# A change to a kernel

A Trainium2 kernel in raw Bass. Each change is traced through the code before it is run; then its result is given, and at the end why.

## The inputs

From the reference program:

~~~python
kernel_name = 'mk_hybrid_d1_jaxref_r8_64bb93'
~~~

The reference program's inputs, by name, type and shape:

~~~text
L0_attn_a_x: float32 [8, 512, 128]
L0_attn_a_Wq: float32 [128, 128]
L0_attn_a_Wk: float32 [128, 128]
L0_attn_a_Wv: float32 [128, 128]
L0_attn_a_Wb: float32 [16, 128]
L0_attn_a_Wo: float32 [128, 128]
L0_attn_a_conv_q: float32 [128, 4]
L0_attn_a_conv_k: float32 [128, 4]
L0_attn_a_conv_v: float32 [128, 4]
L0_attn_a_o_norm_w: float32 [8]
L0_attn_b_Wq: float32 [128, 128]
L0_attn_b_Wk: float32 [128, 128]
L0_attn_b_Wv: float32 [128, 128]
L0_attn_b_Wo: float32 [128, 128]
L0_attn_b_bo: float32 [128]
L0_ffn_Wg: float32 [128, 8]
L0_ffn_W1: float32 [8, 128, 256]
L0_ffn_W2: float32 [8, 256, 128]
~~~

## The kernel

This version passes the check below. Parts that the changes do not touch are left out, as marked.

~~~python
from contextlib import ExitStack
import concourse.bass as bass
from concourse import mybir
F32 = mybir.dt.float32
F32R = mybir.dt.float32r
I32 = mybir.dt.int32
ALU = mybir.AluOpType
ACT = mybir.ActivationFunctionType
AX_X = mybir.AxisListType.X
B, L, D = 8, 512, 128
H, HD = 16, 8
KC = 4
E, FF = 8, 256
EV = E // 2
CH = 64
NCH = L // CH
NT = B * CH
J = NT // 128
BS = 4
NB = CH // BS
O_GROUPS = ((0, 6), (6, 12), (12, NB))
PAIRS = BS * (BS - 1) // 2
FC = FF // 128
HV = HD + 1
# ... lines 25 to 42 left out
def bc(ap, axis, n):
    ap = ap.unsqueeze(axis)
    shape = list(ap.shape)
    shape[axis] = n
    return ap.to_broadcast(shape)
def build(nc, d, out):
    with ExitStack() as ctx:
# ... lines 50 to 55 left out
        causal = sb("causal", [128, CH])
        state_mask = sb("state_mask", [128, H, HV])
# ... lines 58 to 67 left out
        bo_rows = sb("bo_rows", [128, D])
        wg = sb("wg", [128, E])
        w1_h = sb("w1_h", [128, E, FF], F32R)
        w1_l = sb("w1_l", [128, E, FF], F32R)
        w2 = sb("w2", [128, E, FC, D])
        eps_ln = sb("eps_ln", [128, 1])
        eps_on = sb("eps_on", [128, 1])
        eps_l2 = sb("eps_l2", [128, 1])
        neg_l2 = sb("neg_l2", [128, 1])
        one_col = sb("one_col", [128, 1])
        x_in = sb("x_in", [128, J, D])
        bn6 = sb("bn6", [128, J, 6])
        mv = sb("mv", [128, J, 2])
        rstd = sb("rstd", [128, J])
        xn = sb("xn", [128, J, D])
        neg_mean = sb("neg_mean", [128, J])
        square_sum = sb("square_sum", [128, J])
        neg_meanf = sb("neg_meanf", [128, J])
        square_sumf = sb("square_sumf", [128, J])
        xnT_h = sb("xnT_h", [128, B, KC - 1 + CH], F32R)
        xnT_l = sb("xnT_l", [128, B, KC - 1 + CH], F32R)
        sig = sb("sig", [128, 3, NT])
        qkv = sb("qkv", [128, 3, NT])
        beta_T = sb("beta_T", [H, NT])
        squares = sb("squares", [128, J, D])
        sq = sig[:, 0:2]
        rqk = sb("rqk", [128, 2, NT])
        pin = sb("pin", [128, 2, HD, CH])
        beta_p = sb("beta_p", [128, CH])
        q_p = sb("q_p", [128, HD, CH])
        q_t = sb("q_t", [128, CH, HD])
        wv = sb("wv", [128, 2 * HD, CH])
        kk = sb("kk", [128, HD, PAIRS, NB])
# ... lines 101 to 107 stand in the diff
        hist = hist_mem[:].rearrange("p (n m d s) -> p n m d s", n=NB + 1, m=HD, d=HD)
        qk = sb("qk", [128, HD, BS, NB])
        qdot = sb("qdot", [128, BS, NB])
        group_size = max(end - first for first, end in O_GROUPS)
        oq_size = group_size * BS * HD * (HD + 1)
        oq_mem = sb("oq_mem", [128, 2 * oq_size])
        w1 = oq_mem[:, 0:E * FF].rearrange("p (e f) -> p e f", e=E)
        later_u = sb("later_u", [128, 2, group_size, HD])
        o_p = sb("o_p", [128, HD, CH])
        o_T = sb("o_T", [128, NT])
        orn = sb("orn", [128, NT])
        osq = orn
        on = sb("on", [128, NT])
        x_r = sb("x_r", [128, J, D])
        bn6f = sb("bn6f", [128, J, 6])
        mvf = sb("mvf", [128, J, 2])
        rstdf = sb("rstdf", [128, J])
        xf = sb("xf", [128, J, D])
        xfT = sb("xfT", [128, NT])
        logit = sb("logit", [128, J, E])
        lmax = sb("lmax", [128, J])
        lsub = sb("lsub", [128, J, E])
        beaten = sb("beaten", [128, J, E * E + E])
        above = beaten[:, :, 0:E * E].rearrange("p j (e f) -> p j e f", e=E)
        beside = beaten[:].rearrange("p j (b k) -> p j b k", b=EV)[:, :, :, E]
        rank = sb("rank", [128, J, E])
        chosen = sb("chosen", [128, J, E])
        pexp = sb("pexp", [128, J, E])
        pick = sb("pick", [128, J, E])
        psum = sb("psum", [128, J])
        rsum = sb("rsum", [128, J])
        gate = sb("gate", [128, J, E])
        gate_now = sb("gate_now", [128, J, E])
# ... lines 141 to 150 left out
        phi_k = sb("phi_k", [128, B, 2, CH])
        q_bd = prod_mem[:, 0:HD * NT].rearrange("p (h t) -> p h t", h=HD)
        phi_q = prod_mem[:, HD * NT:(HD + 1) * NT]
        v_bd = sb("v_bd", [128, B, NP, 2, HV])
        att_size, ktok_size, state_size = 2 * NP * 2 * CH, B * D, B * H * HV
# ... lines 156 to 159 left out
        state = sb("state", [128, B, H, HV])
        den = sb("den", [128, J, H])
        rden = sb("rden", [128, J, H])
        lin_at = [slice(oq_size + NT * k, oq_size + NT * (k + 1)) for k in range(3)]
# ... lines 164 to 173 left out
        before = sb("before", [128, 128])
# ... lines 175 to 197 left out
        gate_part = left_mem[:, 376:384].rearrange("p (s j) -> p s j", s=2)
        STEPS = max(ROOM) // TILE
        sizes = [("sel_shift", SLOTS * 2 * J * E), ("row_shift", SLOTS * 2 * J), ("past", E * STEPS), ("starts", E * E),
                 ("started", MOST_TILES * E), ("tile_row", MOST_TILES), ("tile_table", len(GROUPS) * MOST_TILES * 2),
                 ("pad_at", len(GROUPS) * E), ("tiles", 2 * E), ("first", MOST_TILES), ("expert", MOST_TILES),
                 ("offset", MOST_TILES), ("counts", E), ("shift", E)]
        low_at = {name: sum(size for _, size in sizes[:k]) for k, (name, _) in enumerate(sizes)}
        low = {name: oq_mem[:, low_at[name]:low_at[name] + size] for name, size in sizes}
        sel_shift = low["sel_shift"].rearrange("p (c e) -> p c e", e=E)
        row_shift = low["row_shift"]
        past = low["past"].rearrange("p (e k) -> p e k", e=E)
        starts = low["starts"].rearrange("p (e k) -> p e k", e=E)
        started = low["started"][0:1].rearrange("p (k e) -> p k e", e=E)
        tile_row = low["tile_row"][0:1]
        tile_table = low["tile_table"][0:1].bitcast(I32).rearrange("p (g k c) -> p g k c", g=len(GROUPS), c=2)
        tiles, starting, shift = low["tiles"][:, 0:E], low["tiles"][:, E:2 * E], low["shift"]
        pad_at = low["pad_at"][0:1].bitcast(I32).rearrange("p (g k) -> p g k", g=len(GROUPS))
        BUFFERS = 6
        ROWS_WHY = "a tile starts inside its expert's room, and a pad starts at an expert's count, which is less than the room by a tile"
        EXPERT_WHY = "a tile's expert is the number of experts, of seven, whose tiles start at or below it"
        pin_mem = pin[:].rearrange("p z d t -> p (z d t)")
        kk_mem = kk[:].rearrange("p d k n -> p (d k n)")
        part_mem = wv_part[:].rearrange("p f k n -> p (f k n)")
        even_mem = y_even[:].rearrange("p j d -> p (j d)")
        xs = [pin_mem[:, D * k:D * (k + 1)] for k in range(8)] + [even_mem[:, D * k:D * (k + 1)] for k in range(4)]
        hid_mem = hid[:].rearrange("p h f t -> p (h f t)")
        w1_tile = [(kk_mem, part_mem)[k // 3][:, FF * (k % 3):FF * (k % 3 + 1)] for k in range(4)] + [
            hid_mem[:, FF * k:FF * (k + 1)] for k in range(8)]
        wv_mem = wv[:].rearrange("p f t -> p (f t)")
        hid_tile = [wv_mem[:, 4 * TILE * k:4 * TILE * (k + 1)] for k in range(2)]
        qt_mem = (q_p[:].rearrange("p d t -> p (d t)"), q_t[:].rearrange("p t d -> p (t d)"))
        ys = [qt_mem[k // 2][:, 2 * D * (k % 2):2 * D * (k % 2 + 1)] for k in range(4)]
        xsT = [sig[:, 2, 2 * TILE * k:2 * TILE * (k + 1)] for k in range(2)]
# ... lines 231 to 238 stand in the diff
        s_beta = nc.dram_tensor("s_beta", [NCH, B, H, CH], F32, kind="Internal").ap()
        s_o = nc.dram_tensor("s_o", [B, H, HD, CH], F32, kind="Internal").ap()
        s_x = nc.dram_tensor("s_x", [NCH, 128, J * D], F32, kind="Internal").ap()
        s_xs = [nc.dram_tensor(f"s_xs{g}", [E * ROOM[g], D], F32, kind="Internal").ap() for g in range(len(GROUPS))]
        s_ys = [nc.dram_tensor(f"s_ys{g}", [TILE * TILES[g], D], F32, kind="Internal").ap()
                for g in range(len(GROUPS))]
        go, w_loaded, taps_ready = sem("go"), sem("w_loaded"), sem("taps_ready")
        pool_ready = sem("pool_ready")
        x_loaded, bn_done, mv_ready = sem("x_loaded"), sem("bn_done"), sem("mv_ready")
        rstd_log, rstd_ready, xn_ready = sem("rstd_log"), sem("rstd_ready"), sem("xn_ready")
        mean_ready, xn_centred, xn_squared = sem("mean_ready"), sem("xn_centred"), sem("xn_squared")
        meanf_ready, xf_centred, xf_squared = sem("meanf_ready"), sem("xf_centred"), sem("xf_squared")
        xn_transposed, xnT_ready, halo_kept = sem("xn_transposed"), sem("xnT_ready"), sem("halo_kept")
        xnT_rest, taps_scaled, prep_loaded = sem("xnT_rest"), sem("taps_scaled"), sem("prep_loaded")
        taps_high, taps_low, w1_split = sem("taps_high"), sem("taps_low"), sem("w1_split")
        taps_loaded = [sem(f"taps_loaded_{z}") for z in "kvq"]
        x1_loaded = sem("x1_loaded")
        first_bn, first_mv = sem("first_bn"), sem("first_mv")
        k_squared, k_norms, k_norm_max = sem("k_squared"), sem("k_norms"), sem("k_norm_max")
        k_norm_log, k_norm_ready = sem("k_norm_log"), sem("k_norm_ready")
        projected, sig_exp, sig_log = sem("projected"), sem("sig_exp"), sem("sig_log")
        sig_ready, beta_exp, beta_log = sem("sig_ready"), sem("beta_exp"), sem("beta_log")
        beta_ready, silu_ready = sem("beta_ready"), sem("silu_ready")
        squared, norms, norm_max = sem("squared"), sem("norms"), sem("norm_max")
        norm_log, norm_ready, qk_ready = sem("norm_log"), sem("norm_ready"), sem("qk_ready")
        qkv_stored, kv_loaded, q_loaded = sem("qkv_stored"), sem("kv_loaded"), sem("q_loaded")
        pre, kdot_ready, q_turned = sem("pre"), sem("kdot_ready"), sem("q_turned")
        taken, staged, step, o_part = sem("taken"), sem("staged"), sem("step"), sem("o_part")
        qk_products, qdot_ready = sem("qk_products"), sem("qdot_ready")
        oq_cleared, o_summed = sem("oq_cleared"), sem("o_summed")
        o_stored, o_loaded = sem("o_stored"), sem("o_loaded")
        o_squared, o_norms, o_log = sem("o_squared"), sem("o_norms"), sem("o_log")
        o_rnorm, on_ready, o_projected = sem("o_rnorm"), sem("on_ready"), sem("o_projected")
# ... lines 272 to 301 left out
        TAPS = [slice(KC, 2 * KC), slice(2 * KC, 3 * KC + 1), slice(0, KC)]
# ... lines 303 to 308 left out
        HALF = CH // 2
# ... lines 310 to 319 left out
        def numer_bank(c, j):
            return TB if j % 2 == 0 else MB if c else XB
# ... lines 322 to 331 left out
        def _(sp):
# ... lines 333 to 372 left out
            def pairs_in(c):
# ... lines 374 to 376 left out
                if due(last):
                    sp.wait_ge(staged, last)
# ... lines 379 to 432 left out
            def store_out(n, half):
                part = slice(J // 2 * half, J // 2 * (half + 1))
                sp.wait_ge(mixed, MIXES * (n - N1) + E + half)
                sp.dma_start(out[dense_route(n) - NCH][:, D * part.start:D * part.stop], x2[:, part].rearrange("p j d -> p (j d)")
# ... lines 437 to 667 left out
        def _(pool):
# ... lines 669 to 695 left out
            keys, values = wv[:, 0:HD], wv[:, HD:2 * HD]
            by_step = wv[:].rearrange("p f (n j) -> p f j n", j=BS)
# ... lines 698 to 700 left out
            def delta_keys(c):
                base = PRE_OPS * c
                pool.wait_ge(kv_loaded, 16 * 3 * (c + 1))
                if due(c):
                    pool.wait_ge(staged, 6 * c)
                tt(keys, pin[:, 0], bc(beta_p[:], 1, HD), ALU.mult).then_inc(pre, 1)
                pool.wait_ge(pre, base + 1)
                for i in range(BS - 1):
                    last = tt(kk[:, :, FIRST[i]:FIRST[i + 1]], by_step[:, 0:HD, i + 1:], bc(k_step[:, :, i], 2, BS - 1 - i),
                              ALU.mult)
                    last.then_inc(pre, 1)
                tt(values, pin[:, 1], bc(beta_p[:], 1, HD), ALU.mult).then_inc(pre, 1)
            def delta_solve(c):
                base = PRE_OPS * c + 2 + BS - 1
                pool.wait_ge(kdot_ready, c + 1)
                for i in range(BS - 1):
                    part = wv_part[:, :, 0:BS - 1 - i]
                    pool.wait_ge(pre, base + 2 * i)
                    tt(part, bc(by_step[:, :, i], 2, BS - 1 - i), bc(kdot[:, FIRST[i]:FIRST[i + 1]], 1, 2 * HD), ALU.mult
                       ).then_inc(pre, 1)
                    pool.wait_ge(pre, base + 2 * i + 1)
                    tt(by_step[:, :, i + 1:], by_step[:, :, i + 1:], part, ALU.subtract).then_inc(pre, 1)
            def delta_queries(c):
# ... lines 724 to 728 left out
                tt(qk[:, :, 1:3], bc(q_step[:, :, 1], 2, 2), k_step[:, :, 2:4], ALU.mult).then_inc(qk_products, 1)
                tt(qk[:, :, 3], q_step[:, :, 2], k_step[:, :, 3], ALU.mult).then_inc(qk_products, 1)
            def delta_outputs(c, g):
                first, end = O_GROUPS[g]
                n, at = slice(first, end), GROUP_OPS * (NG * c + g)
# ... lines 734 to 741 left out
                pool.wait_ge(step, 4 * (NB * c + end))
                if due(at):
                    pool.wait_ge(o_part, at)
                for i in range(2):
                    tt(later[:, i], u[:, n, :, 2 + i], bc(qdot[:, 1 + i, n], 2, HD), ALU.mult).then_inc(o_part, 1)
                for j in range(BS):
                    s_at = hist[:, first + (j > 0):end + (j > 0), :, :, BS]
                    tt(oq[:, :, j, :, 0:HD], s_at, bc(turned[:, n, j], 2, HD), ALU.mult
                       ).then_inc(o_part, 1)
                for j, k in ((0, 0), (2, 3)):
                    tt(oq[:, :, j, :, HD], u[:, n, :, k], bc(qdot[:, k, n], 2, HD), ALU.mult).then_inc(o_part, 1)
                pool.wait_ge(o_part, at + 2)
                tt(oq[:, :, 1, :, HD], later[:, 0], later[:, 1], ALU.add).then_inc(o_part, 1)
                pool.wait_ge(o_part, at + 2 + BS)
                rows = oq.rearrange("p n j m d -> p (n j m) d")
                tt(rows[:, :, HD // 2:HD], rows[:, :, 0:HD // 2], rows[:, :, HD // 2:HD], ALU.add).then_inc(o_part, 1)
            def moe_add(n, e):
# ... lines 759 to 761 left out
                tt(x_odd[:], x_odd[:], y_odd[:], ALU.add).then_inc(odd_added, 1)
            def moe_finish(n, even=x2):
# ... lines 764 to 766 left out
                tt(x_odd[:], x_odd[:], even[:], ALU.add).then_inc(odd_added, 1)
# ... lines 768 to 793 left out
            def lin_keep(c):
# ... lines 795 to 797 left out
                tt(x_keep[:], x_b[:], bc(bo_rows[:], 1, J), ALU.add).then_inc(kept, 1)
# ... lines 799 to 848 left out
        def _(act):
            def norm_centre(src, dst, neg_mean, c, mean_ready, centred):
                for j in range(J):
                    nc.scalar.activation(dst[:, j], src[:, j], ACT.Copy, scale=-1.0 / D, accum_out=neg_mean[:, j:j + 1]
# ... lines 853 to 856 left out
            def norm_rstd(dst, square_sum, rstd, own, c, centred, squared, log, ready, apart=squares):
# ... lines 858 to 862 left out
                nc.scalar.activation(rstd[:], square_sum[:], ACT.Ln, bias=eps_ln[:], scale=1.0 / D).then_inc(log, 1)
                act.wait_ge(log, c + 1)
                nc.scalar.activation(rstd[:], rstd[:], ACT.Exp, scale=-0.5).then_inc(ready, 1)
            def norm_scale(dst, rstd, c, ready, done):
                act.wait_ge(ready, c + 1)
                for j in range(J):
                    nc.scalar.activation(dst[:, j], dst[:, j], ACT.Copy, scale=rstd[:, j:j + 1]).then_inc(done, 1)
# ... lines 870 to 874 left out
                norm_rstd(xn, square_sum, rstd, c - 2, c, xn_centred, xn_squared, rstd_log, rstd_ready)
            def xn_scale(c):
                norm_scale(xn, rstd, c, rstd_ready, xn_ready)
            def prep_xn(c):
                xn_centre(c)
                xn_rstd(c)
                xn_scale(c)
            def first_lin_centre():
                act.wait_ge(xb_loaded, 16)
                act.wait_ge(xn_transposed, NCH)
                norm_centre(x_b, xn, neg_mean, NCH - 2, mean_ready, xn_centred)
            def first_lin_rstd():
                norm_rstd(xn, square_sum, rstd, NCH - 2, NCH, xn_centred, xn_squared, rstd_log, rstd_ready)
            def first_lin_scale():
                norm_scale(xn, rstd, NCH, rstd_ready, xn_ready)
            def lin_rstd(c):
                act.wait_ge(mv_ready, J * c)
                nc.scalar.activation(rstd[:], mv[:, :, 1], ACT.Ln, bias=eps_ln[:]).then_inc(rstd_log, 1)
                act.wait_ge(rstd_log, NCH + c + 1)
                nc.scalar.activation(rstd[:], rstd[:], ACT.Exp, scale=-0.5).then_inc(rstd_ready, 1)
            def delta_turn(c):
                act.wait_ge(q_loaded, 16 * (c + 1))
                if due(c):
                    act.wait_ge(o_part, NG * GROUP_OPS * c)
                nc.scalar.copy(q_t[:].rearrange("p t d -> p d t"), q_p[:]).then_inc(q_turned, 1)
            def delta_stage(c, late):
                if late:
                    if due(c):
                        act.wait_ge(step, 4 * NB * c - 1)
                else:
                    act.wait_ge(pre, PRE_OPS * (c + 1))
                    act.wait_ge(taps_low, len(TAPS))
                    if due(c):
# ... lines 908 to 917 stand in the diff
                    act.wait_ge(projected, 4 * c)
                if not first:
                    for x in (xnT_h, xnT_l):
                        nc.scalar.copy(x[:, :, 0:KC - 1], x[:, :, CH:CH + KC - 1]).then_inc(halo_kept, 1)
                    act.wait_ge(halo_kept, 2 * c)
                nc.scalar.copy(xnT_h[:, :, KC - 1:], bank[:, tb, :].rearrange("p (b t) -> p b t", b=B)
                               ).then_inc(xnT_ready, 1)
            def prep_sigmoid(c, z):
                src = bank[:, (QB, KB, QB)[z], :]
                act.wait_ge(projected, 4 * c + z + 1)
                nc.scalar.activation(sig[:, z], src, ACT.Exp, scale=-1.0).then_inc(sig_exp, 1)
                act.wait_ge(sig_exp, 3 * c + z + 1)
                nc.scalar.activation(sig[:, z], sig[:, z], ACT.Ln, bias=one_col[:]).then_inc(sig_log, 1)
                act.wait_ge(sig_log, 3 * c + z + 1)
                nc.scalar.activation(sig[:, z], sig[:, z], ACT.Exp, scale=-1.0).then_inc(sig_ready, 1)
            def prep_beta(c):
                act.wait_ge(projected, 4 * c + 4)
                if due(16 * 4 * c):
                    act.wait_ge(qkv_stored, 16 * 4 * c)
                nc.scalar.activation(beta_T[:], bank[0:H, KB, :], ACT.Exp, scale=-1.0).then_inc(beta_exp, 1)
                act.wait_ge(beta_exp, c + 1)
                nc.scalar.activation(beta_T[:], beta_T[:], ACT.Ln, bias=one_col[0:H]).then_inc(beta_log, 1)
                act.wait_ge(beta_log, c + 1)
                nc.scalar.activation(beta_T[:], beta_T[:], ACT.Exp, scale=-1.0).then_inc(beta_ready, 1)
            def prep_square(c):
                act.wait_ge(silu_ready, 3 * c + 2)
                nc.scalar.activation(sq, qkv[:, 0:2], ACT.Square).then_inc(squared, 1)
            def prep_norm(c):
                act.wait_ge(norms, c + 1)
                nc.scalar.activation(rqk[:], bank[:, QB:QB + 2, :], ACT.Relu, bias=neg_l2[:]).then_inc(norm_max, 1)
                act.wait_ge(norm_max, c + 1)
                nc.scalar.activation(rqk[:], rqk[:], ACT.Ln, bias=eps_l2[:]).then_inc(norm_log, 1)
                act.wait_ge(norm_log, c + 1)
                nc.scalar.activation(bank[:, QB:QB + 2, :], rqk[:], ACT.Exp, scale=-0.5).then_inc(norm_ready, 1)
# ... lines 952 to 954 left out
            def out_norm(c):
                act.wait_ge(o_norms, c + 1)
                nc.scalar.activation(orn[:], bank[:, MB, :], ACT.Ln, bias=eps_on[:], scale=1.0 / HD).then_inc(o_log, 1)
                act.wait_ge(o_log, c + 1)
                nc.scalar.activation(bank[:, MB, :], orn[:], ACT.Exp, scale=-0.5).then_inc(o_rnorm, 1)
            def lin_rstdf(n):
# ... lines 961 to 963 left out
                nc.scalar.activation(rstdf[:], rstdf[:], ACT.Exp, scale=-0.5).then_inc(rstdf_ready, 1)
            def moe_xfT(n):
# ... lines 966 to 968 left out
                nc.scalar.copy(xfT[:], bank[:, MB, :]).then_inc(xfT_ready, 1)
# ... lines 970 to 973 left out
            def moe_take(n):
# ... lines 975 to 978 left out
                nc.scalar.copy(gate_now[:], gate[:]).then_inc(gate_taken, 1)
            def moe_split(n):
# ... lines 981 to 983 left out
                nc.scalar.copy(xT_h[:], xfT[:]).then_inc(xT_ready, 1)
# ... lines 985 to 999 left out
            def last_xf(n):
                late, apart = xf_at[n % 2], orn[:].rearrange("p (j d) -> p j d", j=J)
                act.wait_ge(xr_ready, n + 1)
                act.wait_ge(xf_transposed, n - 1)
                norm_centre(x_late, late, neg_meanf, n, meanf_ready, xf_centred)
                norm_rstd(late, square_sumf, rstdf, n, n, xf_centred, xf_squared, rstdf_log, rstdf_ready, apart)
                norm_scale(late, rstdf, n, rstdf_ready, xf_ready)
            def moe_scale(n, e, wide=True, first=False):
# ... lines 1008 to 1020 left out
                for j in range(J):
                    last = nc.scalar.activation((x_odd if e == 1 else y_odd if e % 2 else y_even)[:, j],
                                                bank[:, y_bank(e, wide), 128 * j:128 * j + 128], ACT.Copy,
                                                scale=gate_now[:, j, e:e + 1])
                last.then_inc((even_scaled, odd_scaled)[e % 2], 1)
            def lin_xT(c):
# ... lines 1027 to 1029 left out
                nc.scalar.copy(xbT, bank[:, YB if c else KB, :]).then_inc(xnT_ready, 1)
# ... lines 1031 to 1104 left out
            def lin_heads(c, half):
                act.wait_ge(phi_ready, 3 * c + 1)
                part = slice(NT // 2 * half, NT // 2 * (half + 1))
                for h in range(HD):
                    last = nc.scalar.activation(q_bd[:, h, part], phi_q[:, part], ACT.Copy, scale=head_mask[:, h:h + 1])
                last.then_inc(qbd_ready, 1)
            def lin_v(c):
# ... lines 1112 to 1114 left out
                for par in range(2):
                    h = slice(64 * par, 64 * par + 64)
                    nc.scalar.copy(v_bd[h, :, :, par, 0:HD], bank[h, YB, :].rearrange(
                        "p (b n e) -> p b n e", b=B, n=NP)).then_inc(v_ready, 1)
            def lin_ktok(c, half):
                act.wait_ge(k_transposed, 2 * c + half + 1)
# ... lines 1121 to 1124 left out
                nc.scalar.copy(k_tok[:, 4 * half:4 * half + 4], bank[:, (YB, TB)[half], :].rearrange(
                    "p (b f) -> p b f", b=4)).then_inc(ktok_ready, 1)
            def lin_outT(c):
# ... lines 1128 to 1130 left out
                nc.scalar.copy(linT, bank[:, MB, :]).then_inc(linT_ready, 1)
            def tile_copy(p):
# ... lines 1133 to 1135 left out
                nc.scalar.copy(xsT[p % 2], bank[:, ZB + p % 2, 0:2 * TILE]).then_inc(tile_xT, 1)
# ... lines 1137 to 1141 left out
            def tile_take(p):
# ... lines 1143 to 1145 left out
                nc.scalar.copy(ys[p % len(ys)], bank[:, XB, 0:2 * D]).then_inc(tile_out, 1)
            def first_rstd(c):
# ... lines 1148 to 1152 left out
                nc.scalar.activation(rstd[:], rstd[:], ACT.Exp, scale=-0.5).then_inc(rstd_ready, 1)
            def taps_round(g):
                act.wait_ge(taps_scaled, g + 1)
                nc.scalar.copy(wtap_h[:, TAPS[g]], wtap[:, TAPS[g]]).then_inc(taps_high, 1)
            def first_sigmoid(c, r):
# ... lines 1158 to 1161 left out
                nc.scalar.activation(sig[:, z], bank[:, FIRST_BANKS[c][name], :], ACT.Exp, scale=-1.0).then_inc(sig_exp, 1)
# ... lines 1163 to 1165 left out
                nc.scalar.activation(sig[:, z], sig[:, z], ACT.Exp, scale=-1.0).then_inc(sig_ready, 1)
            def first_beta(c):
# ... lines 1168 to 1170 left out
                nc.scalar.activation(beta_T[:], bank[0:H, FIRST_BANKS[c]["beta"], :], ACT.Exp, scale=-1.0
# ... lines 1172 to 1175 left out
                nc.scalar.activation(beta_T[:], beta_T[:], ACT.Exp, scale=-1.0).then_inc(beta_ready, 1)
# ... lines 1177 to 1179 left out
            def first_norm(c, z):
# ... lines 1181 to 1186 left out
                nc.scalar.activation(at, rqk[:, z], ACT.Exp, scale=-0.5).then_inc((norm_ready, k_norm_ready)[z], 1)
            def w1_round():
                act.wait_ge(w_loaded, 16 * len(WEIGHTS))
                nc.scalar.copy(w1_h[:], w1).then_inc(w1_split, 1)
# ... lines 1191 to 1195 left out
            prep_xnT(0, first=True, tb=TB)
# ... lines 1197 to 1203 left out
            prep_xnT(1, tb=TB)
# ... lines 1205 to 1506 left out
        def _(pe):
# ... lines 1508 to 1522 left out
            def prep_project(c, z):
# ... lines 1524 to 1531 left out
                split_matmul(bank[:, (QB, KB, QB)[z], :],
                             [(KC * z + k, slice(k, k + CH)) for k in range(KC)]).then_inc(projected, 1)
            def prep_beta(c):
                pe.wait_ge(silu_ready, 3 * c + 2)
                split_matmul(bank[:, KB, :], [(3 * KC, slice(KC - 1, KC - 1 + CH))]).then_inc(projected, 1)
# ... lines 1537 to 1571 left out
            def moe_up(n, e):
# ... lines 1573 to 1575 left out
                for f in range(FC):
                    if due(FC * (E * n + e - 1) + f + 1):
                        pe.wait_ge(hid_ready, FC * (E * n + e - 1) + f + 1)
                    part = slice(128 * f, 128 * f + 128)
                    nc.tensor.matmul(bank[:, ZB + f, :], w1_h[:, e, part], xT_h[:], start=True, stop=False)
                    nc.tensor.matmul(bank[:, ZB + f, :], w1_h[:, e, part], xT_l[:], start=False, stop=False)
                    nc.tensor.matmul(bank[:, ZB + f, :], w1_l[:, e, part], xT_h[:], start=False, stop=True
                                     ).then_inc(z_ready, 1)
            def moe_down(n, e, wide=True, first=False):
# ... lines 1585 to 1592 left out
                elif first:
                    pe.wait_ge(step, 4 * NB * NCH)
                elif due(EV * n + e // 2):
                    pe.wait_ge(odd_scaled, EV * n + e // 2)
                for j in range(J):
                    tokens = slice(128 * j, 128 * j + 128)
# ... lines 1599 to 1606 left out
            def lin_turn(c):
# ... lines 1608 to 1612 left out
                for j in range(J):
                    last = nc.tensor.transpose(bank[:, YB if c else KB, 128 * j:128 * j + 128], xn[:, j], ident[:])
# ... lines 1615 to 1670 left out
            def first_project(c, name):
# ... lines 1672 to 1680 left out
                terms = [(3 * KC, slice(KC - 1, KC - 1 + CH))] if name == "beta" else [
                    (KC * "qkv".index(name) + k, slice(k, k + CH)) for k in range(KC)]
# ... lines 1683 to 1689 left out
            prep_transpose(0, tb=TB)
# ... lines 1691 to 1694 left out
            prep_transpose(1, tb=TB)
# ... lines 1696 to 1713 left out
            def lin_values(c):
                pe.wait_ge(xnT_ready, NCH + c + 1)
                if c == 0:
                    pe.wait_ge(step, 4 * NB * NCH)
                for b in range(B):
                    for par in range(2):
                        last = nc.tensor.matmul(bank[64 * par:64 * par + 64, YB, 64 * b:64 * b + 64],
                                                xbT[:, CH * b:CH * b + CH], wv_b[:, par], start=True, stop=True)
                last.then_inc(v_projected, 1)
            def lin_ktok(c, half):
                pe.wait_ge(phi_ready, 3 * (c + 1))
                if half == 0:
# ... lines 1726 to 1728 left out
                else:
                    pe.wait_ge(step, 4 * NB * NCH)
                for q in range(4):
                    last = nc.tensor.transpose(bank[:, (YB, TB)[half], 128 * q:128 * q + 128],
                                               phi_k[:, 4 * half + q].rearrange("p r t -> p (r t)"), ident[:])
                last.then_inc(k_transposed, 1)
            def lin_scores(c, j):
# ... lines 1736 to 1741 left out
                for p in range(2):
                    b = 2 * j + p
                    for par in range(2):
                        for r in range(2):
                            h = slice(64 * r, 64 * r + 64)
                            last = nc.tensor.matmul(
                                bank[64 * par:64 * par + 64, QB + r, 256 * p:256 * p + 256],
                                phi_k[h, b, 0], q_bd[h, par::2, CH * b:CH * b + CH],
# ... lines 1750 to 1757 left out
            def lin_numer(c, j):
# ... lines 1759 to 1770 left out
                for p in range(2):
                    b = 2 * j + p
                    o = bank[64 * p:64 * p + 64, numer_bank(c, j), 0:H * HV]
                    for r in range(2):
                        for i4 in range(4):
                            n = 4 * r + i4
                            last = nc.tensor.matmul(o[:, 2 * HV * n:2 * HV * n + 2 * HV], att[:, j % 2, r, p, i4],
                                             v_bd[:, b, n].rearrange("p r e -> p (r e)"), start=(n == 0),
                                             stop=(c == 0 and n == NP - 1), skip_group_check=True)
                    if c:
                        last = nc.tensor.matmul(o, phi_q[:, CH * b:CH * b + CH], state[:, b].rearrange("p h e -> p (h e)"),
                                         start=False, stop=True, skip_group_check=True)
                last.then_inc(numer, 1)
            def lin_state(c, k):
# ... lines 1785 to 1788 left out
                for b in range(3 * k, min(3 * k + 3, B)):
                    o = bank[:, TB, H * HV * (b % 3):H * HV * (b % 3) + H * HV]
# ... lines 1791 to 1861 left out
            def dense_down(n, e):
# ... lines 1863 to 1869 left out
                for j in range(J):
                    tokens = slice(128 * j, 128 * j + 128)
# ... lines 1872 to 2235 left out
        def _(dve):
            tt, ts, stt, red = (nc.vector.tensor_tensor, nc.vector.tensor_scalar, nc.vector.scalar_tensor_tensor,
                                nc.vector.tensor_reduce)
            def stats(src, b6, out_mv, bn_done, mv_ready, c):
                for j in range(J):
                    nc.vector.bn_stats(b6[:, j], src[:, j]).then_inc(bn_done, 1)
                done = held(dve, J * (c + 1))
                dve.wait_ge(go, 1)
                dve.wait_ge(bn_done, done)
                for j in range(J):
                    nc.vector.bn_aggr(out_mv[:, j], b6[:, j]).then_inc(mv_ready, 1)
            def normed(dst, src, mvt, r, j, done):
                ts(dst[:, j], src[:, j], mvt[:, j, 0:1], r[:, j:j + 1], ALU.subtract, ALU.mult).then_inc(done, 1)
            def prep_xnT_rest(c, tb=KB):
                dve.wait_ge(xnT_ready, c + 1)
                tt(xnT_l[:, :, KC - 1:], bank[:, tb, :].rearrange("p (b t) -> p b t", b=B),
                   xnT_h[:, :, KC - 1:].bitcast(F32), ALU.subtract).then_inc(xnT_rest, 1)
            def prep_silu(c, z):
                dve.wait_ge(sig_ready, 3 * c + z + 1)
                if z == 0:
                    if due(16 * 4 * c):
                        dve.wait_ge(qkv_stored, 16 * 4 * c)
                tt(qkv[:, z], bank[:, (QB, KB, QB)[z], :], sig[:, z], ALU.mult).then_inc(silu_ready, 1)
            def prep_qk(c):
                dve.wait_ge(norm_ready, c + 1)
                stt(qkv[:, 0], qkv[:, 0], QSCALE, bank[:, QB, :], ALU.mult, ALU.mult).then_inc(qk_ready, 1)
                tt(qkv[:, 1], qkv[:, 1], bank[:, KB, :], ALU.mult).then_inc(qk_ready, 1)
            def delta_take(c, first=False):
                if first:
                    nc.vector.memset(hist[:, 0, :, :, BS], 0.0).then_inc(taken, 1)
                else:
                    dve.wait_ge(step, 4 * NB * c)
                    dve.wait_ge(o_part, GROUP_OPS * (NG * (c - 1) + 1))
# ... lines 2269 to 2275 stand in the diff
                if n:
# ... lines 2277 to 2289 stand in the diff
                tt(hist[:, n, :, :, 0:BS], bc(u[:, n], 2, HD), bc(k_now[2 * n // NB][:, :, t], 1, HD), ALU.mult).then_inc(step, 1)
            def delta_state(c, n):
                dve.wait_ge(step, 4 * (NB * c + n) + 3)
                red(hist[:, n + 1, :, :, BS], hist[:, n], AX_X, ALU.add).then_inc(step, 1)
            def delta_kdot(c):
                dve.wait_ge(pre, PRE_OPS * c + BS)
                red(kdot[:], kk[:].rearrange("p d k n -> p k n d"), AX_X, ALU.add).then_inc(kdot_ready, 1)
            def delta_qdot(c):
                dve.wait_ge(qk_products, 3 * (c + 1))
                red(qdot[:, 0], qk[:, :, 0].rearrange("p d n -> p n d"), AX_X, ALU.add).then_inc(qdot_ready, 1)
                red(qdot[:, 1:], qk[:, :, 1:].rearrange("p d k n -> p k n d"), AX_X, ALU.add, negate=True
                    ).then_inc(qdot_ready, 1)
            def delta_sum(c, g):
                first, end = O_GROUPS[g]
                dve.wait_ge(o_part, GROUP_OPS * (NG * c + g + 1))
                dve.wait_ge(oq_cleared, 2)
                if g == 0:
                    if due(c):
                        dve.wait_ge(o_stored, 16 * c)
                red(o_p[:, :, BS * first:BS * end].rearrange("p m t -> p t m"),
                    oq_mem[:, oq_size * (g % 2):oq_size * (g % 2) + (end - first) * BS * HD * (HD + 1)].rearrange(
                        "p (t m d) -> p t m d", m=HD, d=HD + 1)[:, :, :, HD // 2:], AX_X, ALU.add).then_inc(o_summed, 1)
            def out_on(c):
                dve.wait_ge(o_rnorm, c + 1)
                tt(on[:], o_T[:], bank[:, MB, :], ALU.mult).then_inc(on_ready, 1)
            def out_residual(c, x_r=x_r):
                dve.wait_ge(o_projected, c + 1)
                dve.wait_ge(xr_loaded, 16 * (c + 1))
                tt(x_r[:], x_r[:], bank[:, MB, :].rearrange("p (j d) -> p j d", j=J), ALU.add).then_inc(xr_ready, 1)
            def moe_xn(n, src, j):
                if j == 0:
                    dve.wait_ge(rstdf_ready, n + 1)
# ... lines 2322 to 2325 left out
            def moe_logits(n):
# ... lines 2327 to 2329 left out
                red(lmax[:], lp, AX_X, ALU.max).then_inc(route, 1)
            def moe_above(n):
                dve.wait_ge(route, ROUTE_OPS * n + 2)
                lp = bank[:, MB, 0:J * E].rearrange("p (j e) -> p j e", j=J)
                tt(above, bc(logit[:], 2, E), bc(lp, 3, E), ALU.is_gt).then_inc(route, 1)
                tt(lsub[:], lp, bc(lmax[:], 2, E), ALU.subtract).then_inc(lsub_ready, 1)
            def moe_ties(n):
                dve.wait_ge(route, ROUTE_OPS * n + 3)
                lp = bank[:, MB, 0:J * E].rearrange("p (j e) -> p j e", j=J)
                tt(above[:, :, 4:8, 0:4], bc(logit[:, :, 0:4], 2, 4), bc(lp[:, :, 4:8], 3, 4), ALU.is_ge).then_inc(route, 1)
                for b in (0, 4):
                    tt(above[:, :, b + 2:b + 4, b:b + 2], bc(logit[:, :, b:b + 2], 2, 2), bc(lp[:, :, b + 2:b + 4], 3, 2),
# ... lines 2342 to 2346 left out
            def moe_ranks(n, close=False):
                dve.wait_ge(route, ROUTE_OPS * n + 7)
                red(routing(close)[0], above, AX_X, ALU.add).then_inc(route, 1)
# ... lines 2350 to 2354 left out
            def moe_pick_sum(n, close=False):
                dve.wait_ge(route, ROUTE_OPS * n + 9)
                red(psum[:], routing(close)[1], AX_X, ALU.add).then_inc(route, 1)
# ... lines 2358 to 2360 left out
            def moe_weights(n, close=False):
# ... lines 2362 to 2364 left out
                tt(gate[:], routing(close)[1], bc(rsum[:], 2, E), ALU.mult).then_inc(gate_ready, 1)
# ... lines 2366 to 2383 left out
            def moe_mix(n, e):
# ... lines 2385 to 2391 left out
                for j in range(J):
                    last = stt((y_even if e == E - 2 else x2)[:, j], bank[:, XB, 128 * j:128 * j + 128], gate_now[:, j, e:e + 1],
                               (x2 if e else x_r)[:, j], ALU.mult, ALU.add)
                last.then_inc(added, 1)
            def moe_add(n, e):
# ... lines 2397 to 2401 left out
                tt(x2[:], y_even[:], x2[:] if e else rows_at[dense_route(n)], ALU.add).then_inc(added, 1)
            def dense_mix(n, e):
# ... lines 2404 to 2411 left out
                for j in range(J):
                    last = stt(x2[:, j], bank[:, y_bank(e, True), 128 * j:128 * j + 128], gate_now[:, j, e:e + 1],
                               x2[:, j] if e else rows_at[dense_route(n)][:, j], ALU.mult, ALU.add)
# ... lines 2415 to 2428 left out
            def taps_scale(g):
                z = (1, 2, 0)[g]
                rows = slice(KC * z, KC * z + KC)
# ... lines 2432 to 2434 left out
                tt(wtap[:, rows], bc(wqkv[:, z], 1, KC), wtap[:, rows], ALU.mult).then_inc(taps_scaled, 1)
# ... lines 2436 to 2456 left out
            by_step = wv[:].rearrange("p f (n j) -> p f j n", j=BS)
            k_step = pin[:, 0].rearrange("p d (n j) -> p d j n", j=BS)
            def first_keys():
                dve.wait_ge(kv_loaded, 16 * 3)
                tt(wv[:, 0:HD], pin[:, 0], bc(beta_p[:], 1, HD), ALU.mult).then_inc(pre, 1)
                dve.wait_ge(pre, 1)
                for i in range(BS - 1):
                    tt(kk[:, :, FIRST[i]:FIRST[i + 1]], by_step[:, 0:HD, i + 1:], bc(k_step[:, :, i], 2, BS - 1 - i),
                       ALU.mult).then_inc(pre, 1)
                tt(wv[:, HD:2 * HD], pin[:, 1], bc(beta_p[:], 1, HD), ALU.mult).then_inc(pre, 1)
            def first_solve():
                base = 2 + BS - 1
                dve.wait_ge(kdot_ready, 1)
                for i in range(BS - 1):
                    part = wv_part[:, :, 0:BS - 1 - i]
                    dve.wait_ge(pre, base + 2 * i)
                    tt(part, bc(by_step[:, :, i], 2, BS - 1 - i), bc(kdot[:, FIRST[i]:FIRST[i + 1]], 1, 2 * HD), ALU.mult
                       ).then_inc(pre, 1)
                    dve.wait_ge(pre, base + 2 * i + 1)
                    tt(by_step[:, :, i + 1:], by_step[:, :, i + 1:], part, ALU.subtract).then_inc(pre, 1)
# ... lines 2477 to 2551 left out
            def step1(i, prep=True, out=True, moe=True, ahead=True, first=False, dense=True):
                delta_take(i, first)
                for blk in range(NB):
# ... lines 2555 to 2567 left out
            prep_xnT_rest(0, tb=TB)
# ... lines 2569 to 2574 left out
            prep_xnT_rest(1, tb=TB)
# ... lines 2576 to 2607 left out
            def lin_phi(c):
# ... lines 2609 to 2611 left out
                else:
                    dve.wait_ge(step, 4 * NB * NCH)
                stt(phi_q, bank[:, QB, :], 0.0, phi_min[:, 0], ALU.max, ALU.add).then_inc(phi_ready, 1)
                for r in range(2):
                    stt(phi_k[:, :, r], bank[:, KB, :].rearrange("p (b t) -> p b t", b=B), 0.0,
                        phi_min[:, 1].rearrange("p (b t) -> p b t", b=B), ALU.max, ALU.add).then_inc(phi_ready, 1)
            def lin_att(c, j):
# ... lines 2619 to 2623 left out
                tt(att[:, j % 2].rearrange("p r b i t -> p (r b i) t"),
                   bank[:, QB:QB + 2, :].rearrange("p r (n t) -> p (r n) t", t=CH),
                   bc(causal[:], 1, 16), ALU.mult).then_inc(att_ready, 1)
            def lin_out(c, j):
# ... lines 2628 to 2630 left out
                src = bank[:, numer_bank(c, j), 0:H * HV].rearrange("p (h e) -> p h e", h=H)
                ts(den[:, j], src[:, :, HD], LIN_EPS, None, ALU.add).then_inc(lin_part, 1)
# ... lines 2633 to 2635 left out
                tt(lin[:, j].rearrange("p (h e) -> p h e", h=H), src[:, :, 0:HD], bc(rden[:, j], 2, HD), ALU.mult
                   ).then_inc(lin_ready, 1)
            def lin_state(c, k):
                dve.wait_ge(state_parts, 3 * c + k + 1)
                nb = min(3, B - 3 * k)
                tt(dstate[:, 3 * k:3 * k + nb].rearrange("p b h e -> p b (h e)"),
                   bank[:, TB, 0:nb * H * HV].rearrange("p (b f) -> p b f", b=nb),
                   bc(state_mask[:].rearrange("p h e -> p (h e)"), 1, nb), ALU.mult).then_inc(state_masked, 1)
                if k == 2:
                    dve.wait_ge(state_masked, 3 * (c + 1))
                    dve.wait_ge(numer, J * (c + 1))
                    tt(state[:], state[:], dstate, ALU.add).then_inc(state_ready, 1)
            def lin_residual(c):
                dve.wait_ge(lin_projected, c + 1)
                dve.wait_ge(kept, c + 1)
                tt(x3_at[c], x_keep[:], bank[:, MB, :].rearrange("p (j d) -> p j d", j=J), ALU.add).then_inc(x3_ready, 1)
# ... lines 2652 to 2656 left out
            def select(n):
# ... lines 2658 to 2668 left out
                for j in range(J):
                    dve.wait_ge(selected, done + (3 if j == 0 else 4 + j))
                    tt(ahead[:, slot(n), j + 1], ahead[:, slot(n), j], mask[:, slot(n), j], ALU.add).then_inc(selected, 1)
            def rows(n):
# ... lines 2673 to 2675 left out
                tt(sel_row, sel[:, slot(n)], bc(place_at, 1, 2), ALU.mult).then_inc(route_part, 1)
                dve.wait_ge(route_part, 4 * k + 1)
                red(row_sum[:, slot(n)], sel_row, AX_X, ALU.add).then_inc(route_part, 1)
                dve.wait_ge(route_part, 4 * k + 2)
                nc.vector.tensor_copy(row_at[:, k], row_sum[:, slot(n)]).then_inc(rows_ready, 1)
            def gates(n):
# ... lines 2682 to 2685 left out
                tt(sel_gate, sel[:, slot(n)], bc(routing(True)[1], 1, 2), ALU.mult).then_inc(route_part, 1)
# ... lines 2687 to 2689 left out
                red(gate_part, sel_gate, AX_X, ALU.add).then_inc(route_part, 1)
                dve.wait_ge(route_part, 4 * k + 4)
                dve.wait_ge(psum_inv, n + 1)
                tt(gate_of[:, k], gate_part, bc(rsum[:], 1, 2), ALU.mult).then_inc(gate_ready, 1)
            def table(g):
                one, many, base = slice(0, 1), TILES[g], TABLE_OPS * g
# ... lines 2696 to 2702 left out
                tt(past[:, :, 0:steps], bc(counts, 2, steps), bc(tile_steps[:, 0:steps], 1, E), ALU.is_gt).then_inc(tabled, 1)
                dve.wait_ge(tabled, base + 3)
                red(tiles, past[:, :, 0:steps], AX_X, ALU.add).then_inc(tabled, 1)
                dve.wait_ge(tabled, base + 4)
                tt(starts, bc(tiles, 1, E), lower[:], ALU.mult).then_inc(tabled, 1)
                dve.wait_ge(tabled, base + 5)
                red(starting, starts, AX_X, ALU.add).then_inc(tabled, 1)
                dve.wait_ge(tabled, base + 6)
                tt(started[:, 0:many], bc(number, 2, E), bc(starting[one], 1, many), ALU.is_ge).then_inc(tabled, 1)
                red(total[:], low["tiles"][one, E - 1:2 * E:E], AX_X, ALU.add).then_inc(tabled, 1)
                dve.wait_ge(tabled, base + 8)
                red(expert, started[:, 0:many, 1:], AX_X, ALU.add).then_inc(tabled, 1)
                ts(tile_row[:, 0:many], number, total[:], None, ALU.is_lt).then_inc(tabled, 1)
                dve.wait_ge(tabled, base + 9)
                tt(started[:, 0:many], started[:, 0:many], bc(starting[one], 1, many), ALU.mult).then_inc(tabled, 1)
                nc.vector.tensor_copy(tile_table[:, g, 0:many, 1], expert).then_inc(tabled, 1)
                dve.wait_ge(tabled, base + 11)
                red(first, started[:, 0:many], AX_X, ALU.max).then_inc(tabled, 1)
# ... lines 2721 to 2725 left out
                stt(tile_table[:, g, 0:many, 0], expert, float(ROOM[g]), tile_row[:, 0:many], ALU.mult, ALU.add).then_inc(tabled, 1)
                stt(shift, starting, float(TILE), expert_at[:, g], ALU.mult, ALU.subtract).then_inc(tabled, 1)
            def back(g):
                k, count = SPARSE.index(GROUPS[g][0]), len(GROUPS[g])
                rows_of = slice(0, 2 * J * count)
                dve.wait_ge(tabled, TABLE_OPS * g + 17)
                dve.wait_ge(route_part, 4 * (k + count))
                tt(sel_shift[:, rows_of], sel[:, 0:count].rearrange("p c s j e -> p (c s j) e"),
                   bc(shift, 1, 2 * J * count), ALU.mult).then_inc(tabled, 1)
                dve.wait_ge(tabled, TABLE_OPS * g + 18)
                red(row_shift[:, rows_of], sel_shift[:, rows_of], AX_X, ALU.add).then_inc(tabled, 1)
                dve.wait_ge(tabled, TABLE_OPS * g + 19)
                tt(back_at[:, k:k + count].rearrange("p c s j -> p (c s j)"), row_sum[:, 0:count].rearrange("p c s j -> p (c s j)"),
                   row_shift[:, rows_of], ALU.add).then_inc(tabled, 1)
            def combine(n):
                k, x = SPARSE.index(n), rows_at[n]
                dve.wait_ge(gathered[k % 2], 16 * 2 * J * (k // 2 + 1))
                for s in range(2):
                    if s:
                        dve.wait_ge(combined, 2 * k + 1)
                    for j in range(J):
                        last = stt(x[:, j], gathered_at[k % 2][:, s, j], gate_of[:, k, s, j:j + 1], x[:, j],
                                   ALU.mult, ALU.add)
# ... lines 2749 to 2950 left out
def kernel(**inputs):
# ... lines 2952 to 2957 left out
    def rows(x):
        x = x.reshape(J, 2, NCH, CH, D).transpose(2, 1, 3, 0, 4)
# ... lines 2960 to 2962 left out
    arrays = {
# ... lines 2964 to 2978 left out
        "causal": (p[:, None] % CH <= np.arange(CH)[None]).astype(f),
        "lower": np.broadcast_to((np.arange(E)[None] < np.arange(E)[:, None]).astype(f), (128, E, E)),
        "state_mask": np.broadcast_to((p[:, None, None] // HD == np.arange(H)[None, :, None]), (128, H, HV)).astype(f),
# ... lines 2982 to 2990 left out
    y = r.results[0]["out_x"].reshape(NCH, 2, CH, J, D).transpose(3, 1, 0, 2, 4)
    return np.ascontiguousarray(y.reshape(B, L, D))
~~~

## The check

Each version is built for the chip and then run in the instruction-level simulator with its race detector on. The run must end, and the outputs must be finite and agree with the reference within bounds. A version can fail by a data race, a semaphore race, a deadlock, NaN or inf, wrong values, a read of memory that it has not written, or a refusal by the build. The simulator fills memory that was never written with NaN and refuses most reads of bytes that still belong to an earlier tile. The race detector takes semaphore waits and drains, with what follows from them, as order. Queue order serves between TensorE's matmuls and transposes, except in the row-tile case below; on another engine it does not order a compute instruction's write after an earlier compute instruction's read, whatever the distance. It also counts as data races, when nothing orders them, two engines on one PSUM bank and 32-partition quadrant, reads included; two matmuls from different row tiles of one tiling mode into one bank and quadrant; and two Pool instructions in which different Q7 cores both read or both write the same 16 partitions, the cores being counted from each operand's start partition. A wait on an engine's compute instruction covers its earlier compute instructions. Most reads of SBUF or PSUM bytes last written under another tensor's name are refused, padding included.

## Change 1, to the kernel above

~~~diff
--- before.py
+++ after.py
@@ -101,7 +101,7 @@
         kdot = sb("kdot", [128, PAIRS, NB])
         wv_part = sb("wv_part", [128, 2 * HD, BS - 1, NB])
         prod_mem = sb("prod_mem", [128, CH * HD * HV])
-        prod = prod_mem[:].rearrange("p (n m e j) -> p n m e j", n=NB, m=HD, e=HV)
+        prod = prod_mem[:].rearrange("p (n a m e j) -> p n a m e j", n=NB, a=BS // 2, m=HD, e=HV)
         wtap = prod_mem[:, 0:(3 * KC + 1) * D].rearrange("p (k f) -> p k f", f=D)
         u = sb("u", [128, NB, HD, BS])
         hist_mem = sb("hist_mem", [128, (NB + 1) * HD * HD * (BS + 1)])
@@ -231,8 +231,9 @@
         gathered_at = [m[:, 0:2].rearrange("p s (j d) -> p s j d", j=J) for m in (sig, qkv)]
         bank = ctx.enter_context(nc.psum_tensor("bank", [128, 8, 512], F32))
         TB, QB, KB, MB, XB, ZB, YB = 0, 1, 2, 3, 4, 5, 7
-        nw, k_now = [[bank[:, at, HD * CH // 2 * part:HD * CH // 2 * (part + 1)].rearrange("p (d t) -> p d t", d=HD)
-                      for at in (TB, YB)] for part in range(2)]
+        staged_at = [[bank[:, at, HD * CH // 2 * part:HD * CH // 2 * (part + 1)] for part in range(2)] for at in (TB, YB)]
+        nw = [half.rearrange("p (n a d j) -> p n a d j", n=NB // 2, a=BS // 2, d=HD) for half in staged_at[0]]
+        k_now = [half.rearrange("p (d t) -> p d t", d=HD) for half in staged_at[1]]
         def y_bank(e, wide):
             return YB if wide and e % 2 else XB
         s_qkv = nc.dram_tensor("s_qkv", [NCH, 3, B, D, CH], F32, kind="Internal").ap()
@@ -908,10 +909,11 @@
                         act.wait_ge(step, 4 * (NB * c - NB // 2) - 1)
                 t = slice(HALF * late, HALF * late + HALF)
                 n = slice(NB // 2 * late, NB // 2 * late + NB // 2)
-                nc.scalar.activation(nw[late], wv[:, 0:HD, t], ACT.Copy, scale=-1.0).then_inc(staged, 1)
+                nc.scalar.activation(nw[late].rearrange("p n a d j -> p (n a) d j"),
+                                     wv[:, 0:HD, t].rearrange("p d (x j) -> p x d j", j=2), ACT.Copy, scale=-1.0).then_inc(staged, 1)
                 nc.scalar.copy(k_now[late], pin[:, 0, :, t]).then_inc(staged, 1)
-                nc.scalar.copy(prod[:, n, :, HD].rearrange("p n m j -> p m n j"),
-                               wv[:, HD:2 * HD, t].rearrange("p m (n j) -> p m n j", j=BS)).then_inc(staged, 1)
+                nc.scalar.copy(prod[:, n, :, :, HD].rearrange("p n a m j -> p (n a) m j"),
+                               wv[:, HD:2 * HD, t].rearrange("p m (x j) -> p x m j", j=2)).then_inc(staged, 1)
             def prep_xnT(c, first=False, tb=KB):
                 act.wait_ge(xn_transposed, c + 1)
                 if due(4 * c):
@@ -2269,7 +2271,6 @@
                     red(hist[:, 0, :, :, BS], hist[:, NB, :, :, BS].unsqueeze(3), AX_X, ALU.add).then_inc(taken, 1)
                 dve.wait_ge(taken, c + 1)
             def delta_products(c, n, first=False):
-                t = slice(BS * (n % (NB // 2)), BS * (n % (NB // 2)) + BS)
                 for g, (begin, _) in enumerate(O_GROUPS):
                     if g and n == begin - 1 and not first:
                         dve.wait_ge(o_part, GROUP_OPS * (NG * (c - 1) + g + 1))
@@ -2277,13 +2278,16 @@
                     dve.wait_ge(step, 4 * (NB * c + n))
                 if n in (0, NB // 2):
                     dve.wait_ge(staged, 6 * c + (5 if n else 2))
-                tt(prod[:, n, :, 0:HD], bc(hist[:, n, :, :, BS], 3, BS), bc(nw[2 * n // NB][:, :, t], 1, HD),
-                   ALU.mult).then_inc(step, 1)
+                state_now = hist[:, n, :, :, BS].rearrange("p m d -> p (m d)").unsqueeze(1).unsqueeze(3)
+                tt(prod[:, n, :, :, 0:HD].rearrange("p a m d j -> p a m (d j)"),
+                   state_now.to_broadcast([128, BS // 2, HD * HD, 2]),
+                   bc(nw[2 * n // NB][:, n % (NB // 2)].rearrange("p a d j -> p a (d j)"), 2, HD), ALU.mult).then_inc(step, 1)
             def delta_u(c, n):
                 dve.wait_ge(step, 4 * (NB * c + n) + 1)
                 if n in (0, NB // 2):
                     dve.wait_ge(staged, 6 * c + (6 if n else 3))
-                red(u[:, n], prod[:, n].rearrange("p m e j -> p m j e"), AX_X, ALU.add).then_inc(step, 1)
+                red(u[:, n].rearrange("p m (a j) -> p a m j", j=2), prod[:, n].rearrange("p a m e j -> p (a m) j e"), AX_X, ALU.add
+                    ).then_inc(step, 1)
             def delta_outer(c, n):
                 t = slice(BS * (n % (NB // 2)), BS * (n % (NB // 2)) + BS)
                 dve.wait_ge(step, 4 * (NB * c + n) + 2)
~~~

### Trace

1. The hunks, in order.
 - `prod` is re-viewed over the same `prod_mem` as (n, a, m, e, j).
 - `nw` becomes (n, a, d, j) over PSUM bank TB. `k_now` keeps (d, t) over bank YB. `staged_at` is a new helper name.
 - `delta_stage` writes `nw[late]` and the value row of `prod` through (x, d, j) and (x, m, j) patterns.
 - `delta_products` drops `t`, and its `tt` uses the new patterns with a separately shaped state operand.
 - `delta_u` reduces (a m) j e into a rearranged `u[:, n]`.
 - No wait, increment or semaphore changes.

2. Size of `prod`. `prod_mem` holds CH*HD*HV = 64*8*9 = 4608 words per partition. The new view has n=16, a=2, m=8, e=9, so j = 4608/2304 = 2. Steps are n 288, a 144, m 18, e 2, j 1. The old n step was 8*9*4 = 288, so each block n keeps its byte range. `wtap`, `q_bd` and `phi_q` slice `prod_mem` directly and do not move.

3. Size of `nw`. Each half is HD*CH//2 = 256 words. With n=8, a=2, d=8, j inferred as 2, steps are 32, 16, 2, 1. The comprehension gives `staged_at[0]` = the two TB halves and `staged_at[1]` = the two YB halves. So `nw[0]` and `nw[1]` are words 0:256 and 256:512 of TB, as before. `k_now` is likewise the same memory with the same (d, t) shape. `delta_outer` still reads `k_now[2 * n // NB][:, :, t]` and defines its own `t`, which closes the question for that reader.

4. Staging of negated w. The output "p n a d j -> p (n a) d j" merges because 32 = 2*16, giving [128,16,8,2]. The input `wv[:, 0:HD, t]` is [128,8,32], split to x=16, j=2 and turned to [128,16,8,2] with steps 2, 64, 1. Shapes match. Element x=2n+a, j is token 4n+2a+j. For late=1, t = 32:64, and x=0 is token 32, block 8, found at `n % 8 = 0` of `nw[1]`. The write is fp32 into PSUM by ScalarE, a legal 4-byte dtype.

5. Staging of values. `prod[:, n, :, :, HD]` leaves p n a m j with steps 288, 144, 18, 1. (n a) merges since 288 = 2*144, giving [128,16,8,2]. The source `wv[:, HD:2 * HD, t]` becomes [128,16,8,2]. For n=3, a=1, m=5, j=0 the destination is 3*288+144+90+16 = 1114, holding token 14 of feature 5. `delta_u` must read the same word (step 8).

6. Product output. `prod[:, n, :, :, 0:HD]` has steps 144, 18, 2, 1 with counts 2, 8, 8, 2. (d j) merges into 16 elements at step 1, so the output is [128,2,8,16], three free dims. The value row at e=8 starts at offset 16 of each m and is not covered.

7. Product inputs. The state `hist[:, n, :, :, BS]` has m step 40 and d step 5, and (m d) merges since 40 = 8*5. After both unsqueezes it is [128,1,64,1], broadcast to [128,2,64,2]. The second input is `nw` at block n%8, [128,2,16], with `bc(..., 2, HD)` giving [128,2,8,16]. All three have 256 elements per partition. Stream order for the output is a, m, d, j; for the state it is a, (m d), j; for nw it is a, m, (d j). Take element 100: a=0, m=6, offset 4, so d=2, j=0. The state gives index 50 = 6*8+2, j=0. Values therefore pair correctly as state[m,d] * nw[token 2a+j, d].

8. Is the shape difference, (2,64,2) against (2,8,16), refused? The instruction holds a separate step/count list per operand, and the Trainium skill describes its layout as three 3-D patterns. The hardware form fits. The Trainium skill does not say whether the builder demands equal shapes rather than equal counts. This remains the open risk. Only one input is in PSUM (`nw`); `hist` is SBUF, so the one-PSUM-input rule holds. All start at partition 0.

 Reduction input: "p (a m) j e" merges since 144 = 8*18, giving [128,16,2,9], with j step 1 and e step 2. For n=3, a=1, m=5, j=0, e=8 the word is 864+144+90+16 = 1114, the one written in step 5. The output `u[:, n]`, (m, 4 tokens), becomes [128,2,8,2] with steps 2, 4, 1. Its order a, m, j has 32 elements and equals the input's (a m), j. u[m, 2a+j] is right. The shapes (16,2) and (2,8,2) differ again while counts agree; the same open point applies.

9. Consumers of `u`: `delta_outer` reads `u[:, n]` as (m, s), and the Pool code reads `u[:, n, :, 2 + i]`. The token index is still the last axis, so both get their old values. The sum still runs over e = 0..8 in the same sequence, so rounding does not change.

10. Ordering. First product, c=0, n=0: waits `staged` >= 2, after the negated w and the keys; `delta_u` waits `step` >= 1 and `staged` >= 3. At n=8: `staged` >= 5, then 6. A middle trip, n=5: it waits `step` >= 4*5 = 20, then its u waits 21 and its outer 22. Last, n=15: steps 60, 61, 62, 63.
 Restaging for c=1, early half: `step` >= 4*(16-8)-1 = 31 covers product, u and outer of block 7 (increments 29, 30, 31). Thus the last readers of `nw[0]`, `prod` blocks 0..7 and `k_now[0]` are finished. Late half: `step` >= 4*16*1-1 = 63 covers block 15's outer. Early writes touch `prod` words 0:2304 and the late ones 2304:4608, so DVE on blocks 8..15 during early staging of the next chunk touches other SBUF bytes.

11. PSUM bank TB. ScalarE writes `nw[0]` for chunk c+1 in TB; could VectorE be reading `nw[1]` of chunk c there? The threshold 31 alone would allow that, in the same bank and quadrant. The lines shown before line 908 and the call schedule are partly left out, so this order cannot be completed on the page. The change neither moves the staging call nor alters which bank or half each access uses, so the set of overlapping accesses and their orders is unchanged by it.

12. Unseen first-read question: every product word e=0..7 for both a is written (2*8*16 = 256), and the value row adds 2*8*2 = 32, totalling 288 = the whole block. No NaN word enters the reduction. The removed `t` is not used by any remaining line of `delta_products`.

13. Weighing. Addresses, pairing, coverage and waits all close. The riskiest new access is the state read as [128,2,64,2] against an output of [128,2,8,16]; numerically the equal stream order of step 7 closes it. Refusal over unequal shapes is the only remaining route to failure, and no printed line establishes such a rule. The forecast is a pass, with a build refusal as the alternative.

Verdict before the run: it passes the check (chance of passing: 80 in 100).

### Result

The version failed with a data race.

~~~text
PsumBankConflict: PSUM bank conflict (core 0): DVE READ(bank) and the earlier Activation WRITE(bank) both use PSUM bank 0, partitions 0-31, and nothing orders them: the earlier instruction is Activation instruction #74 and engine DVE is only synchronized with Activation instructions through #68.
Prior Instruction I-3727 : ACT Activation out=[dt.float32@bank_set+256:[[4096, 128], [1, 256]]] in=[dt.float32@wv_set+32:[[1024, 128], [2, 16], [64, 8], [1, 2]], 0, -1, 0] func=ActivationFunctionType.Copy  update:S[staged]++1
Current Instruction I-11422 : DVE TensorTensor wait:S[staged]>=2 out=[dt.float32@prod_mem_set:[[4608, 128], [18, 16], [1, 16]]] in=[dt.float32@hist_mem_set+4:[[5440, 128], [0, 2], [5, 64], [0, 2]], dt.float32@bank_set:[[4096, 128], [16, 2], [0, 8], [1, 16]]] op=AluOpType.mult  update:S[step]++1
~~~

## Trying a fix

The message sets the product of block 0, which reads `nw[0]` in bank 0 after `staged` >= 2, against the late `nw` copy (source `wv`+32), which writes word 256 of the same bank and is covered by no wait of DVE. The old comprehension had `part` outside and `at` inside: `nw` was half 0 of TB and of YB, and `k_now` half 1 of each. So index 0, the early half of the chunk, lay in TB and index 1, the late half, in YB. The new `staged_at` has `at` outside, so `nw` took both halves of TB and `k_now` both of YB; early reads then share a bank with late writes, in both lists. A repair can restore early TB, late YB. Swapping the loops does this for both lists; another wait would delay the staging and change the schedule instead.

~~~diff
--- before.py
+++ after.py
@@ -232,5 +232,5 @@
         bank = ctx.enter_context(nc.psum_tensor("bank", [128, 8, 512], F32))
         TB, QB, KB, MB, XB, ZB, YB = 0, 1, 2, 3, 4, 5, 7
-        staged_at = [[bank[:, at, HD * CH // 2 * part:HD * CH // 2 * (part + 1)] for part in range(2)] for at in (TB, YB)]
+        staged_at = [[bank[:, at, HD * CH // 2 * part:HD * CH // 2 * (part + 1)] for at in (TB, YB)] for part in range(2)]
         nw = [half.rearrange("p (n a d j) -> p n a d j", n=NB // 2, a=BS // 2, d=HD) for half in staged_at[0]]
         k_now = [half.rearrange("p (d t) -> p d t", d=HD) for half in staged_at[1]]
~~~

`nw[1]` and `k_now[1]` return to YB, so late staging and early reads use different banks, as in the passing kernel. Each half still has 256 words, so the new inner layouts fit and no wait changes. The build accepted the unequal operand shapes. The remaining risk is that the simulator pairs them otherwise than in stream order, or refuses them when the product or the reduction into `u` executes; the message came at the first product, so neither is yet shown. Chance of passing: 88 in 100.

The patched version passed the check.

The run confirms the loop order as the fault and shows that the unequal operand shapes pass in the simulator; the patched version was not run on a chip. The patch cures the fault, adds no wait and keeps the new layouts. Two wordings need correcting. "is covered by no wait of DVE" does not hold from block 8 on, which waits for `staged` >= 5. "`k_now[1]` return to YB" is false: it was there already, and `k_now[0]` returned to TB.

## Why change 1 failed

The PSUM page of the Trainium skill makes the bank and 32-partition quadrant the unit to guard between engines, not the address. Before the change, late staging wrote only YB in PSUM, whose staged words are first read after the block 8 wait, and that protected these lines. ScalarE write against VectorE read is measured there as a collision, so on a chip an overlap in time could return wrong data and status 1004 (not run).

The trace in hindsight. The forecast was wrong. Step 3 said `nw[0]` and `nw[1]` are "words 0:256 and 256:512 of TB, as before", and that `k_now` is "the same memory". It expanded the new comprehension correctly but never the removed one, whose outer loop is `for part in range(2)`. Step 1 had already made the same error by saying that `k_now` "keeps" its view over bank YB. Step 13 rested on it when it said that "waits all close" and that a refusal over unequal shapes was "the only remaining route to failure"; both statements are false.

Step 11 asked the right kind of question about two halves in one bank, then closed it with "The change neither moves the staging call nor alters which bank or half each access uses", which is false, and so is what it drew from that, that the set of overlapping accesses and their orders is unchanged. It also looked only at early staging of the next chunk. The pair in the message is late staging against block 0, visible from `staged, 6 * c + (5 if n else 2)`.

The open risk in step 8, unequal operand shapes, did not cause a failure: the patched version keeps those shapes and passed.

To carry over. When a nested comprehension that hands out PSUM slices is rewritten, expand the old and new forms element by element and compare banks. Then check that a half which one engine writes while another engine may read the other half lies in another bank or in other 32-partition quadrants, or that a wait orders the two accesses.
